# A change to a kernel

A Trainium2 kernel in raw Bass. Each change is traced through the code before it is run; then its result is given, and at the end why.

## The inputs

The reference program's inputs, by name, type and shape:

~~~text
x: float32 [8, 512, 256]
ctx_1024: float32 [8, 1601, 256]
L0_attn_past_kv: float32 [16, 16, 16]
L0_attn_W_qkv: float32 [256, 768]
L0_attn_gn_weight: float32 [16]
L0_attn_gn_bias: float32 [16]
L0_xattn_Wq: float32 [256, 256]
L0_xattn_bq: float32 [256]
L0_xattn_Wk: float32 [256, 256]
L0_xattn_bk: float32 [256]
L0_xattn_Wv: float32 [256, 256]
L0_xattn_bv: float32 [256]
L0_xattn_Wo: float32 [256, 256]
L0_xattn_bo: float32 [256]
L0_ffn_gate_w: float32 [8, 256]
L0_ffn_lb_bias: float32 [8]
L0_ffn_expert_gate_w: float32 [8, 128, 256]
L0_ffn_expert_up_w: float32 [8, 128, 256]
L0_ffn_expert_down_w: float32 [8, 256, 128]
L0_ffn_shared_gate_w: float32 [256, 256]
L0_ffn_shared_up_w: float32 [256, 256]
L0_ffn_shared_down_w: float32 [256, 256]
~~~

## The kernel

This version passes the check below. Parts that the changes do not touch are left out, as marked.

~~~python
from contextlib import ExitStack
import numpy as np
import concourse.bass as bass
from concourse import mybir
F32 = mybir.dt.float32
BF16 = mybir.dt.bfloat16
F32R = mybir.dt.float32r
ALU = mybir.AluOpType
ACT = mybir.ActivationFunctionType
AX = mybir.AxisListType
P = 128
B, T, D, H = 8, 512, 256, 16
HD = D // H
TT = T // P
KT = D // P
HT = P // HD
NT = B * TT
S = 1601
SC = -(-S // P)
# ... lines 20 to 23 left out
SPLIT_PASSES = ((1, 0), (0, 1), (0, 0))
# ... lines 25 to 34 left out
def retention(nc, x_all, ln2, io, cross_inputs):
    with ExitStack() as ctx:
        def sb(name, shape, dt=F32):
            return ctx.enter_context(nc.sbuf_tensor(name, shape, dt))
        def sem(name):
            return ctx.enter_context(nc.semaphore(name))
        ps = ctx.enter_context(nc.psum_tensor("r_ps", [P, 8, 512], F32))
        ident = sb("r_ident", [P, P])
# ... lines 43 to 56 left out
        xnT = [sb(f"r_xnT{part}", [P, KT, T], F32R) for part in ("_rounded", "_rest")]
# ... lines 58 to 81 left out
        x_loaded, consts = sem("x_loaded"), sem("r_consts")
        filled, drained_v, drained_a = sem("r_filled"), sem("r_drained_v"), sem("r_drained_a")
        rounded, chunk_stats = sem("r_rounded"), sem("r_chunk_stats")
# ... lines 85 to 94 left out
        def wait_drained(engine, b, upto):
# ... lines 96 to 99 left out
            if by_act:
                engine.wait_ge(drained_a, b * R_ACT + n)
            else:
                engine.wait_ge(drained_v, b * R_VEC + (KT + n))
        block = ctx.enter_context(nc.Block())
        @block.sync
        def _(sp):
            sp.dma_start(x_all[:, 0:TT, :], io["x"][0].rearrange("(n p) d -> p n d", p=P)).then_inc(x_loaded, 16)
            sp.dma_start(ident[:], io["ident"]).then_inc(ident_loaded, 16)
            sp.dma_start(wqkv[:], io["wqkv"].rearrange("(k p) n -> p k n", p=P)).then_inc(rw_loaded, 16)
            for t, name in ((kscale, "kscale"), (qdecay, "qdecay"), (headmask, "headmask"),
                            (blockmask, "blockmask"), (chunkdecay, "chunkdecay"), (meanw, "meanw"),
                            (decay, "decay"), (past, "past"), (gw, "gw"), (gb, "gb")):
                sp.dma_start(t[:], io[name]).then_inc(consts, 16)
            for b in range(1, B):
                sp.wait_ge(x_loaded, 16 * b)
                sp.dma_start(x_all[:, b * TT:(b + 1) * TT, :],
                             io["x"][b].rearrange("(n p) d -> p n d", p=P)).then_inc(x_loaded, 16)
            cross_inputs.load(sp, io)
        @block.tensor
        def _(pe):
# ... lines 121 to 142 left out
            def product(out_, lhs, rhs):
                for n, (l, r) in enumerate(SPLIT_PASSES):
                    for kk in range(KT):
                        m = pe.matmul(out_, lhs(l, kk), rhs(r, kk), start=n == 0 and kk == 0,
                                      stop=n == len(SPLIT_PASSES) - 1 and kk == KT - 1)
                return m
            def batch(b, last=False):
# ... lines 150 to 157 left out
                for part in range(2):
                    if part and not first:
                        stats(b - 1)
                    for f in range(KT):
                        product(ps[:, bank(), :],
                                lambda l, kk: w_parts[l][:, kk, part * D + f * P:part * D + (f + 1) * P],
                                lambda r, kk: xnT[r][:, kk, :]).then_inc(filled, 1)
                for c in range(TT):
# ... lines 166 to 168 left out
                    if c == 0:
                        pe.wait_ge(drained_a, b * R_ACT + 2 * KT)
# ... lines 171 to 173 left out
                def scores(c):
                    banks = [bank() for _ in range(TT)]
                    for f in range(KT):
                        if c == 0:
                            pe.wait_ge(q_wide, b * KT * HPAIR + (f + 1) * HPAIR)
                        for i, o in enumerate(banks):
                            rows = slice(32 * i, 32 * (i + 1))
# ... lines 181 to 227 left out
            pe.wait_ge(consts, 16 * NCONST)
# ... lines 229 to 236 left out
        def _(act):
# ... lines 238 to 243 left out
            def keep(b, k, dst):
                nc.scalar.activation(dst, read(b, k), ACT.Copy).then_inc(drained_a, 1)
            def widen(b, f):
                act.wait_ge(drained_a, b * R_ACT + (f + 1))
# ... lines 248 to 250 left out
            def round_rows(b, k):
                for f in range(KT):
                    nc.scalar.activation(xnT[0][:, f, :], read(b, k + f), ACT.Copy).then_inc(rounded, 1)
            def keep_out(b, k, c):
                nc.scalar.activation(rT[:, c].rearrange("p f t -> p (f t)"), read(b, k)[:, 0:D],
                                     ACT.Copy).then_inc(drained_a, 1)
# ... lines 257 to 279 left out
            nc.scalar.activation(w_parts[0][:], wqkv[:], ACT.Copy).then_inc(rw_rounded, 1)
            round_rows(0, -KT)
            act.wait_ge(consts, 16 * NCONST)
# ... lines 283 to 289 left out
        def _(pool):
# ... lines 291 to 293 left out
            nc.gpsimd.tensor_tensor(w_parts[1][:], wqkv[:], w_parts[0][:], ALU.subtract).then_inc(rw_split, 1)
            pool.wait_ge(consts, 16 * NCONST)
            def decay_q(b):
                pool.wait_ge(drained_a, b * R_ACT + KT)
# ... lines 298 to 301 left out
            def group_norm(b):
                pool.wait_ge(affine_ready, b + 1)
                nc.gpsimd.tensor_tensor(pool_carrier[:], ga[:], gbm[:], ALU.add)
                for f in range(KT):
                    nc.gpsimd.tensor_scalar(y[:, f, :].rearrange("p (c t) -> p c t", c=TT), rT[:, :, f, :], ga[:, f:f + 1], gbm[:, f:f + 1],
                                            ALU.mult, ALU.add).then_inc(y_ready, 1)
# ... lines 308 to 313 left out
        def _(dve):
# ... lines 315 to 322 left out
            def row_moments(b):
# ... lines 324 to 330 left out
                nc.vector.tensor_scalar(var[:], lmv[:, :, 1], EPS, None, ALU.add).then_inc(var_ready, 1)
# ... lines 332 to 341 left out
            def second_moments(b):
                for half in range(2):
                    dve.wait_ge(y_filled, b * 2 + (half + 1))
                    xb = x_all[:, bass.ds(b * TT + 2 * half, 2), :]
                    nc.vector.tensor_tensor(xb, xb, ps[:, Y_BANKS[half], :].rearrange("p (t d) -> p t d", t=2),
                                            ALU.add).then_inc(x1_ready, 1)
# ... lines 348 to 355 left out
            def batch_moments(chunks):
# ... lines 357 to 360 left out
                nc.vector.scalar_tensor_tensor(out=rs2[:, 1:2], in0=rmv[:, 0:1], scalar=rmv[:, 0:1],
                                               in1=rmv[:, 1:2], op0=ALU.mult, op1=ALU.add).then_inc(stats_ready, 1)
            def batch_variance(b):
# ... lines 364 to 367 left out
                nc.vector.tensor_copy(var[:], rmv[:, 1:2].broadcast_to([P, TT])).then_inc(var_ready, 1)
            def batch_affine(n):
# ... lines 370 to 373 left out
                nc.vector.tensor_tensor(gbm[:], gb[:], gbm[:], ALU.subtract).then_inc(affine_ready, 1)
            def keep_xnT(rows, f, o):
                dve.wait_ge(rounded, rows * KT + (f + 1))
                nc.vector.tensor_tensor(xnT[1][:, f, :], ps[:, o, :], xnT[0][:, f, :],
                                        ALU.subtract).then_inc(drained_v, 1)
            def batch(b, roots, first=False, last=False):
# ... lines 380 to 390 left out
                for c in range(TT):
                    o = item()
                    nc.vector.tensor_tensor(kd[:, c, :], ps[:, o, 0:D], kscale[:], ALU.mult)
                    nc.vector.tensor_copy(vz[:, c, :, 0:4:3, :], ps[:, o, D:2 * D].rearrange(
                        "p (h x d) -> p h x d", x=2, d=HD)).then_inc(drained_v, 1)
# ... lines 396 to 403 left out
                def states(c):
                    for f in range(KT):
# ... lines 406 to 409 left out
                        else:
                            link(nc.vector.tensor_tensor(stmp[:], ps[:, o, 0:P], blockmask[:], ALU.mult))
                            nc.vector.scalar_tensor_tensor(out=state[:, c + 1, f, :], in0=state[:, c, f, :],
                                                           scalar=chunkdecay[:, f:f + 1], in1=stmp[:],
                                                           op0=ALU.mult, op1=ALU.add).then_inc(drained_v, 1)
                            dve.wait_ge(drained_v, b * R_VEC + (KT + r_drains(False, k[0])))
                def output(c):
                    assert items[k[0]] == "out"
                    k[0] += 1
                    dve.wait_ge(drained_a, b * R_ACT + r_drains(True, k[0], items))
# ... lines 420 to 448 left out
            dve.wait_ge(consts, 16 * NCONST)
# ... lines 450 to 471 left out
G = 4
GH = H // G
# ... lines 474 to 476 left out
XR = NB * HD
MR = 2
ROWS = 64
PAIRS = GH // 2
FULL = S // 512
TAIL_AT = FULL * 512 - 1
TAIL = S - TAIL_AT
W_BANKS = 4
S_BANKS = 3
PIECE = 256
K_COLS = [(i * PIECE, w) for i, w in enumerate(widths(S, PIECE))]
Q_COLS = [(i * PIECE, w) for i, w in enumerate(widths(T, PIECE))]
NQ, NK = len(Q_COLS), len(K_COLS)
SPLITS = KT * NQ + KT * NK
WHOLE = 4
# ... lines 492 to 497 stand in the diff
    for pair in range(PAIRS):
        out += [("max", g, pair, half, t, i) for t in range(TT) for i in range(FULL) for half in range(2)]
        out += [("tails", g, pair, half) for half in range(2)]
    return out
def q_pieces():
    return [("q", f, i) for f in range(KT) for i in range(NQ)]
# ... lines 504 to 510 stand in the diff
        for c, item in zip(chunks, items):
            at[g][c].append(item)
    others = [c for c in range(SC) if c not in (NORM_CHUNK, SHIFT_CHUNK)]
    if prev:
        spread(0, (NORM_CHUNK, 4, 5, 7, 8), [("norm", G - 1), ("oT", 0), ("oT", 1), ("wo", 0), ("wo", 1)])
    for g in range(1, G):
        at[g][NORM_CHUNK].append(("norm", g - 1))
    for g in range(G):
        if g < G - 1 or following:
# ... lines 520 to 529 stand in the diff
    second = [[[] for _ in range(SC)] for _ in range(G)]
    early = 2 * 2 * AHEAD
    for g in range(G):
        if g < G - 1 or following:
            todo = maxima_items((g + 1) % G)
            if prev or g:
                todo = todo[early:]
            for c in range(SC - AHEAD):
                n = 2 * -(-len(todo) // (2 * (SC - AHEAD - c)))
                first[g][c] += todo[0:2]
                second[g][c] += todo[2:n]
                todo = todo[n:]
            assert not todo
        if g < G - 2 or following:
            todo = maxima_items((g + 2) % G)[:early]
            for c in range(SC - AHEAD, SC):
                first[g][c] += todo[0:2]
                second[g][c] += todo[2:4]
                todo = todo[4:]
    pieces = pieces_of(prev, following)
    return [[(first[g][c], pieces[g][c], second[g][c]) for c in range(SC)] for g in range(G)]
# ... lines 551 to 558 stand in the diff
    return out + [("shift", 0)]
def drains(items, by_act):
    return sum((item[0] in BY_ACT) == by_act for item in items)
PLANS = [work_of(b > 0, b < B - 1) for b in range(B)]
PROLOGUE = prologue_items()
END = [("norm", G - 1), ("oT", 0), ("oT", 1), ("wo", 0), ("wo", 1)]
# ... lines 565 to 567 left out
CHUNKS = SC * G
LEADER, TRAILER = -1, B
# ... lines 570 to 574 left out
def done(b, item):
    return NTH[index_of(b, item)]
def split_no(b, kind, f, i):
    if b == 0:
        ahead = {"q": NK + f * NQ, "k": f * (NK + KT * NQ)}
    else:
        ahead = {"q": f * NQ, "k": KT * NQ + f * NK}
    return b * SPLITS + ahead[kind] + i
class Stats:
    def __init__(self, nc, ctx):
        self.bst = ctx.enter_context(nc.sbuf_tensor("f_bst", [P, NT, 6], F32))
        self.mv = ctx.enter_context(nc.sbuf_tensor("f_mv", [P, NT, 2], F32))
        self.rows = (B - 1) * TT
class CrossInputs:
    def __init__(self, nc, ctx):
        def sb(name, shape):
            return ctx.enter_context(nc.sbuf_tensor(name, shape, F32))
# ... lines 592 to 601 stand in the diff
        self.consts, self.ctx_loaded = sem("x_consts"), sem("ctx_loaded")
        self.ones_set, self.zero_set, self.vst_set = sem("ones_set"), sem("zero_set"), sem("vst_set")
# ... lines 604 to 612 stand in the diff
        pool.memset(self.zero[:], 0.0).then_inc(self.zero_set, 1)
        pool.memset(self.ones(), 1.0).then_inc(self.ones_set, 1)
# ... lines 615 to 621 stand in the diff
            return ctx.enter_context(nc.sbuf_tensor(name, shape, dt))
        def sem(name):
# ... lines 624 to 641 stand in the diff
        xn, xnT = o_all, oT
        mx = sb("x_mx", [P, GH, TT, FULL + 1])
        mparts = sb("x_mparts", [P, TT, GH, MR], F32R)
        mrows = sb("x_mrows", [GH * MR, T], F32R)
        rden = sb("x_rden", [P, TT, GH])
        k_dram = nc.dram_tensor("k_parts", [B, KT, 2, P, S], F32, kind="Internal").ap()
        q_dram = nc.dram_tensor("q_parts", [B, KT, 2, P, T], F32, kind="Internal").ap()
        pv_zeroed, identr_ready, ones_loaded = sem("pv_zeroed"), sem("identr_ready"), sem("ones_loaded")
        ones_set, zero_set, vst_set = given.ones_set, given.zero_set, given.vst_set
        filled, drained_v, drained_a = sem("w_filled"), sem("w_drained_v"), sem("w_drained_a")
        s_filled, exp_done, pv_used = sem("s_filled"), sem("exp_done"), sem("pv_used")
        pv_evac = sem("pv_evac")
        xn_ready, m_loaded = sem("x_xn_ready"), sem("m_loaded")
# ... lines 655 to 660 stand in the diff
        MLOADS = 16 * GH
        KQ = 16 * 2 * NB * 2
        def split(engine, ops, dst, n, count, w):
            engine.wait_ge(drained_a, count)
            whole = rest[:, n % WHOLE, 0:w]
            ops.tensor_tensor(dst(0), whole, zero[:].broadcast_to([P, w]), ALU.add).then_inc(split_step, 1)
            engine.wait_ge(split_step, n + 1)
            ops.tensor_tensor(dst(1), whole, dst(0), ALU.subtract).then_inc(split_done, 1)
            engine.wait_ge(split_done, n + 1)
        def split_q(engine, ops, b, f, i, count):
# ... lines 671 to 694 stand in the diff
                    if "k" in which:
                        sp.wait_ge(k_spilled[f], b * 16 + 16)
                    if f == 0 and "q" in which:
                        sp.wait_ge(q_spilled, b * 16 + 16)
                for name, dst, src, parts in (("q", qst[g], q_dram, QPARTS), ("k", kst[g], k_dram, KPARTS)):
                    for half in range(2 if name in which else 0):
                        for n, part in enumerate(parts):
                            at = half * ROWS + n * HD
                            rows = src[b, f, part, lo:lo + GH * HD, :].rearrange("(j h d) c -> h d j c", h=2, d=HD)
                            sp.dma_start(dst[at:at + HD, :, :].bitcast(F32), rows[half]).then_inc(kq_loaded[g], 16)
            def attended(b, g):
                sp.wait_ge(s_filled, GH * (b * CHUNKS + (g + 1) * SC))
            def load_shift(g, count):
                sp.wait_ge(drained_a, count)
                for j in range(GH):
                    at = (j % 2) * ROWS + XR
                    sp.dma_start(qst[g][at:at + MR, j // 2, :].bitcast(F32),
                                 mrows[j * MR:(j + 1) * MR, :].bitcast(F32)).then_inc(m_loaded, 16)
            sp.wait_ge(ones_set, 1)
            for g in range(G):
                for half in range(2):
                    at = half * ROWS + XR
                    sp.dma_start(kst[g][at:at + MR, :, :].bitcast(F32), ones).then_inc(ones_loaded, 16)
            spill_k(0, 0)
            load_group(0, 0, "k")
            spill_q(0)
# ... lines 721 to 735 stand in the diff
                    load_group(b, G - 1)
                for g in range(G):
                    if following and g > 1:
                        attended(b, g - 1)
                        load_group(b + 1, g - 1)
                    if g < G - 1 or following:
                        load_shift((g + 1) % G, done(b, ("shift", (g + 1) % G)))
                    if following and g == 1:
                        spill_q(b + 1)
                        spill_k(b + 1, 0)
                        load_group(b + 1, 0)
                    if following and g == 2:
                        spill_k(b + 1, 1)
# ... lines 749 to 754 stand in the diff
                                 kst[g][rows, pair, TAIL_AT:S], start=True, stop=True)
            def fill(b, n, g=0):
                item = STREAM[n]
                kind = item[0]
                if n >= W_BANKS:
                    pe.wait_ge(drained_a if STREAM[n - W_BANKS][0] in BY_ACT else drained_v, NTH[n - W_BANKS])
                o = ps[:, WORK + n % W_BANKS, :]
                if kind == "xnT":
                    pe.wait_ge(xn_ready, b + 2)
                    for t in range(TT):
                        m = pe.transpose(o[:, t * P:(t + 1) * P], xn[:, t, item[1] * P:(item[1] + 1) * P], ident[:])
                elif kind == "q":
                    _, f, i = item
                    pe.wait_ge(drained_a, done(b, ("xnT", 1)))
                    c, w = Q_COLS[i]
                    for kk in range(KT):
                        m = pe.matmul(o[:, 0:w], wq[:, kk, f * P:(f + 1) * P], xnT[:, kk, c:c + w],
# ... lines 772 to 789 stand in the diff
                        pe.wait_ge(kq_loaded[mg], KQ * (1 if b < 0 else b + 1 + (mg <= g)))
                    rows = slice(half * ROWS, half * ROWS + XR)
                    m = pe.matmul(o, qst[mg][rows, pair, t * P:(t + 1) * P], kst[mg][rows, pair, i * 512:(i + 1) * 512],
                                  start=True, stop=True)
                elif kind == "tails":
                    _, mg, pair, half = item
# ... lines 796 to 802 left out
                elif kind == "shift":
                    pe.wait_ge(drained_v, done(b, ("tails", item[1], PAIRS - 1, 1)))
# ... lines 805 to 808 left out
                elif kind == "norm":
                    pe.wait_ge(pv_evac, b * G + g)
                    for t in range(TT):
                        m = pe.transpose(o[:, t * P:(t + 1) * P], ou[:, t * P:(t + 1) * P], ident[:])
                elif kind == "oT":
                    pe.wait_ge(drained_v, done(b, ("norm", G - 1)))
                    for t in range(TT):
                        m = pe.transpose(o[:, t * P:(t + 1) * P], o_all[:, t, item[1] * P:(item[1] + 1) * P],
                                         ident[:])
                elif kind == "wo":
                    pe.wait_ge(drained_a, done(b, ("oT", 1)))
                    for half in range(2):
                        t = 2 * item[1] + half
                        for kk in range(KT):
                            m = pe.matmul(o[:, half * D:(half + 1) * D], oT[:, kk, t * P:(t + 1) * P], wo[:, kk, :],
                                          start=kk == 0, stop=kk == KT - 1)
                m.then_inc(filled, 1)
            def values(b, g, q):
                if q == 0:
                    if b or g:
# ... lines 829 to 835 stand in the diff
                for j in range(GH):
                    slot = (GH * x + issued(j)) % (2 * GH)
                    m = pe.matmul(ps[32 * j:32 * j + HD + 1, PV, :], vst[g][0:w, q, j, :],
                                  probs[0:w, slot, :], start=q == 0, stop=q == SC - 1)
                m.then_inc(pv_used, 1)
            def issued(j):
                return 2 * (j // 2) + (1 - j % 2)
            def scores(b, g, c, pair):
                w = min(P, S - c * P)
                for h in (1, 0):
                    n = GH * (b * CHUNKS + g * SC + c) + issued(2 * pair + h)
                    if n >= S_BANKS:
                        pe.wait_ge(exp_done, n - S_BANKS + 1)
                    rows = slice(h * ROWS, h * ROWS + XR + MR)
                    pe.matmul(ps[0:w, n % S_BANKS, :], kst[g][rows, pair, c * P:c * P + w],
                              qst[g][rows, pair, :], start=True, stop=True).then_inc(s_filled, 1)
# ... lines 852 to 863 left out
            for b in range(B):
                for g in range(G):
                    pe.wait_ge(m_loaded, MLOADS * (b * G + g + 1))
                    for c in range(SC):
# ... lines 868 to 874 left out
                        elif b or g:
                            values(b - (g == 0), (g - 1) % G, SC - 1)
            values(B - 1, G - 1, SC - 1)
# ... lines 878 to 881 left out
        def _(act):
            def drain(b, n, g=0):
# ... lines 884 to 886 left out
                if kind == "q":
                    _, f, i = item
                    keep_whole(o, bq[:, f:f + 1], split_no(b + 1, "q", f, i), Q_COLS[i][1], n)
                elif kind == "k":
                    _, f, i = item
                    keep_whole(o, bk[:, f:f + 1], split_no(b + 1, "k", f, i), K_COLS[i][1], n)
# ... lines 893 to 902 stand in the diff
                    act.wait_ge(filled, n + 1)
                    nc.scalar.activation(xnT[:, item[1], :], o, ACT.Copy).then_inc(drained_a, 1)
                elif kind == "oT":
                    act.wait_ge(filled, n + 1)
                    nc.scalar.activation(oT[:, item[1], :], o, ACT.Copy).then_inc(drained_a, 1)
                elif kind == "shift":
                    if b >= 0:
                        act.wait_ge(m_loaded, (b * G + g + 1) * MLOADS)
                    act.wait_ge(filled, n + 1)
                    nc.scalar.activation(mrows[:], o[0:GH * MR, :], ACT.Copy).then_inc(drained_a, 1)
            def keep_whole(o, bias, i, w, n):
# ... lines 914 to 924 stand in the diff
            n = len(PROLOGUE)
            for b in range(B):
                for g in range(G):
                    for c in range(SC):
                        w = min(P, S - c * P)
                        for pair in range(2):
                            x = b * CHUNKS + g * SC + c
                            for s in range(GH * x + 2 * pair, GH * x + 2 * pair + 2):
# ... lines 933 to 935 left out
                                nc.scalar.activation(probs[0:w, s % (2 * GH), :], ps[0:w, s % S_BANKS, :],
                                                     ACT.Exp, scale=HD ** -0.5).then_inc(exp_done, 1)
                            if c == 1 and pair == 0 and (b or g):
                                if b and g == 0:
                                    act.wait_ge(drained_v, done(b - 1, ("norm", G - 2)))
                                elif b and g == 1:
                                    act.wait_ge(drained_v, done(b, ("norm", G - 1)))
                                elif g >= 2:
                                    act.wait_ge(drained_v, done(b, ("norm", g - 2)))
                                evacuate(b * G + g)
                            for item in [item for part in PLANS[b][g][c][2 * pair:2 * pair + 2] for item in part]:
# ... lines 947 to 949 left out
            act.wait_ge(drained_v, done(B - 1, ("norm", G - 2)))
            evacuate(B * G)
            for n in range(STARTS[-1], len(STREAM)):
                if STREAM[n][0] in BY_ACT:
                    drain(TRAILER, n)
# ... lines 955 to 967 stand in the diff
                nc.gpsimd.tensor_tensor(xb, xb, bo[:].unsqueeze(1).broadcast_to([P, TT, D]), ALU.add).then_inc(biased, 1)
# ... lines 969 to 979 stand in the diff
                if b:
# ... lines 981 to 993 stand in the diff
        @block.vector
        def _(dve):
            steps = [0]
            def link(ins):
                steps[0] += 1
                ins.then_inc(link_x, 1)
                dve.wait_ge(link_x, steps[0])
            def normalise(b):
                for t in range(TT):
                    row = b * TT + t
                    ins = nc.vector.tensor_scalar(xn[:, t, :], x_all[:, row, :], ln2[:, row, 0:1], ln2[:, row, 1:2],
                                                  ALU.subtract, ALU.mult)
                ins.then_inc(xn_ready, 1)
            def drain(b, n, g=0):
# ... lines 1008 to 1011 left out
                if kind == "max":
                    _, _, pair, half, t, i = item
                    nc.vector.tensor_reduce(out=mx[:, 2 * pair + half, t, i:i + 1], in_=o, axis=AX.X,
                                            op=ALU.max).then_inc(drained_v, 1)
                elif kind == "tails":
                    _, _, pair, half = item
# ... lines 1018 to 1024 left out
                elif kind == "norm":
                    lo = item[1] * GH * HD
                    if item[1] == 0 and b < B - 1:
                        dve.wait_ge(drained_a, done(b, ("xnT", 1)))
# ... lines 1029 to 1034 left out
                elif kind == "wo":
# ... lines 1036 to 1038 left out
                    nc.vector.tensor_tensor(xb, xb, o.rearrange("p (n d) -> p n d", n=2), ALU.add).then_inc(drained_v, 1)
            def shift_of(last, o, b, g):
# ... lines 1041 to 1044 left out
                if b >= 0:
                    dve.wait_ge(drained_a, done(b - 1, ("shift", 0)) if g == 0 else done(b, ("shift", g)))
                link(nc.vector.tensor_copy(mparts[:, :, :, 0], negm))
                nc.vector.tensor_tensor(mparts[:, :, :, 1], negm, mparts[:, :, :, 0],
                                        ALU.subtract).then_inc(drained_v, 1)
            def attended_moments():
                dve.wait_ge(drained_v, done(B - 1, ("wo", 1)))
                for t in range(stats.rows):
                    ins = nc.vector.bn_stats(stats.bst[:, t, :], x_all[:, t, :])
                link(ins)
# ... lines 1055 to 1060 stand in the diff
            dve.wait_ge(zero_set, 1)
            for n, item in enumerate(PROLOGUE):
                if item[0] == "q":
                    split_q(dve, nc.vector, 0, item[1], item[2], NTH[n])
                elif item[0] == "k" and item[1] == 0:
                    split_k(dve, nc.vector, 0, item[1], item[2], NTH[n])
                elif item[0] not in BY_ACT:
                    drain(LEADER, n)
            n = len(PROLOGUE)
            for b in range(B):
                for g in range(G):
                    for c in range(SC):
                        if g == 0 and c == 7 and b < B - 1:
                            dve.wait_ge(drained_a, done(b, ("oT", 1)) if b else done(LEADER, ("xnT", 1)))
                            normalise(b + 1)
                        for item in [item for part in PLANS[b][g][c] for item in part]:
# ... lines 1077 to 1107 left out
def feed_forward(nc, x_all, stats, io, out, rows):
    with ExitStack() as ctx:
        def sb(name, shape, dt=F32):
            return ctx.enter_context(nc.sbuf_tensor(name, shape, dt))
        def sem(name):
            return ctx.enter_context(nc.semaphore(name))
# ... lines 1114 to 1116 left out
        ident = sb("f_ident", [P, P])
# ... lines 1118 to 1133 left out
        shift = sb("f_shift", [P, NT])
        xn = sb("f_xn", [P, NT, D])
        xnT = sb("f_xnT", [P, KT, NT * P])
# ... lines 1137 to 1176 left out
        first_consts, consts, stored, link_f = sem("f_first_consts"), sem("f_consts"), sem("f_stored"), sem("f_link")
# ... lines 1178 to 1203 left out
        def at_least(engine, semaphore, count):
            if count > 0:
                engine.wait_ge(semaphore, count)
# ... lines 1207 to 1210 left out
        def wait_rows(engine, n):
            if n in BY_SCALAR:
                engine.wait_ge(xn_scaled, (BY_SCALAR.index(n) + 1) * TT)
            else:
                engine.wait_ge(xn_ready, by_vector.index(n) + 1)
        block = ctx.enter_context(nc.Block())
        @block.sync
        def _(sp):
            sp.dma_start(ident[:], io["ident"]).then_inc(first_consts, 16)
            sp.dma_start(gate_w[:], io["gate_w"].rearrange("(k p) n -> p k n", p=P)).then_inc(first_consts, 16)
            for t, name in ((lb, "lb"), (ones, "ones"), (upper, "upper"), (tile_at, "tile_at"), (tile_no, "tile_no"),
                            (place_no, "place_no"), (token_no, "token_no"), (token_tile, "token_tile")):
                sp.dma_start(t[:], io[name]).then_inc(consts, 16)
            for t, name in ((wg, "wg"), (wu, "wu")):
                sp.dma_start(t[:], io[name][:, E * P:].rearrange("(k p) n -> p k n", p=P)).then_inc(ws_loaded, 16)
            sp.dma_start(wd[:], io["wd"][E * P:].rearrange("(k p) n -> p k n", p=P)).then_inc(ws_loaded, 16)
            for n, name in enumerate(("wg", "wu")):
                sp.dma_start(egu[:, :, n, :], io[name][:, 0:E * P].rearrange("(k p) n -> p k n", p=P)).then_inc(w_loaded, 16)
            sp.dma_start(ed[:], io["wd"][0:E * P].rearrange("(k p) n -> p k n", p=P)).then_inc(w_loaded, 16)
# ... lines 1230 to 1247 left out
        def _(pe):
# ... lines 1249 to 1286 left out
            def gate_up(n, j):
                number = n * SH + j
                cols = slice(n * T, (n + 1) * T)
# ... lines 1290 to 1338 left out
            def turn_hid(q):
# ... lines 1340 to 1343 left out
                pe.transpose(ps[:, UP, 0:P], e_hid[:, q % 2, :], ident[:]).then_inc(eT_filled, 1)
# ... lines 1345 to 1362 left out
            pe.wait_ge(consts, 16 * NCONST)
# ... lines 1364 to 1374 left out
            at = {}
# ... lines 1376 to 1402 left out
        def _(act):
# ... lines 1404 to 1411 left out
            def keep_logitsT(h):
                act.wait_ge(logitsT_filled, h + 1)
                at_least(act, logits_filled, h)
                nc.scalar.activation(logitsT[:], ps[:, GATE, :], ACT.Copy).then_inc(logitsT_kept, 1)
            def keep_turned(n):
                for f in range(KT):
                    act.wait_ge(turned, n * KT + f + 1)
                    nc.scalar.activation(xnT[:, f, n * T:(n + 1) * T], ps[:, turn_bank(n) + f, :],
                                         ACT.Copy).then_inc(xnT_kept, 1)
# ... lines 1421 to 1428 left out
            def keep_xT(q):
                act.wait_ge(xT_filled, q + 1)
                at_least(act, gu_filled, q - 1)
                nc.scalar.activation(xT[:, q % 2, :], ps[:, MISC + q % 2, 0:D], ACT.Copy).then_inc(xT_kept, 1)
# ... lines 1433 to 1436 left out
            def keep_y(q):
# ... lines 1438 to 1441 left out
                nc.scalar.activation(yt[:, k % Y_SLOTS, i, :], ps[:, DOWN + q % 2, 0:D], ACT.Copy).then_inc(y_kept, 1)
# ... lines 1443 to 1469 left out
        def _(pool):
# ... lines 1471 to 1495 left out
        def _(dve):
# ... lines 1497 to 1508 left out
            def guard(n):
                nc.vector.tensor_scalar(mv[:, ROOTS[n], 1], mv[:, ROOTS[n], 1], EPS, None, ALU.add).then_inc(var_ready, 1)
# ... lines 1511 to 1534 left out
            def add_down(n):
                for half in range(2):
# ... lines 1537 to 1542 left out
                    nc.vector.tensor_tensor(xb, xb, ps[:, DOWN + half, :].rearrange("p (t d) -> p t d", t=2),
                                            ALU.add).then_inc(down_drained, 1)
# ... lines 1545 to 1724 left out
def build(nc, io, out, stage=3):
    with ExitStack() as ctx:
# ... lines 1727 to 1729 left out
        rows = Rows(nc)
# ... lines 1731 to 1737 left out
        else:
            with nc.semaphore("dbg") as dbg, nc.Block() as block:
                @block.sync
                def _(sp):
# ... lines 1742 to 1771 left out
def kernel(**inputs):
# ... lines 1773 to 1775 left out
    def rows(v):
# ... lines 1777 to 1801 left out
    io = {}
    for name in arrays:
        arrays[name] = np.ascontiguousarray(arrays[name])
        io[name] = nc.dram_tensor("in_" + name, arrays[name].shape,
# ... lines 1806 to 1810 left out
~~~

## The check

Each version is built for the chip and then run in the instruction-level simulator with its race detector on. The run must end, and the outputs must be finite and agree with the reference within bounds. A version can fail by a data race, a semaphore race, a deadlock, NaN or inf, wrong values, a read of memory that it has not written, or a refusal by the build. The simulator fills memory that was never written with NaN and refuses most reads of bytes that still belong to an earlier tile.

## Change 1, to the kernel above

~~~diff
--- before.py
+++ after.py
@@ -492,6 +492,9 @@
 AHEAD = 4
 NORM_CHUNK, SHIFT_CHUNK = 2, SC - 3
 NEGM_AT = 320
+V_IN_K = SC - 8
+PLACES = 3
+V_ORDER = list(range(V_IN_K, SC)) + list(range(V_IN_K))
 BY_ACT = ("xnT", "q", "k", "v", "shift", "oT")
 def maxima_items(g):
     out = []
@@ -504,7 +507,7 @@
 def k_pieces(f):
     return [("k", f, i) for i in range(NK)]
 def v_pieces():
-    return [("v", c) for c in range(SC)]
+    return [("v", c) for c in V_ORDER]
 def pieces_of(prev, following):
     at = [[[] for _ in range(SC)] for _ in range(G)]
     def spread(g, chunks, items):
@@ -520,10 +523,10 @@
             at[g][SHIFT_CHUNK].append(("shift", (g + 1) % G))
     if following:
         q, k, v = q_pieces(), [k_pieces(f) for f in range(KT)], v_pieces()
-        spread(0, (6, 9, 11, 12), [v[0], ("xnT", 0), ("xnT", 1), q[0]])
-        spread(1, others, q[1:4] + k[0] + v[1:2])
-        spread(2, others, k[1] + v[2:6])
-        spread(3, others, v[6:13])
+        spread(0, (9, 11, 12), [("xnT", 0), ("xnT", 1), q[0]])
+        spread(1, others, q[1:4] + k[0])
+        spread(2, others, k[1] + v[0:4])
+        spread(3, others, v[4:13])
     return at
 def work_of(prev, following):
     first = [[[] for _ in range(SC)] for _ in range(G)]
@@ -551,8 +554,9 @@
 def order(plan):
     return [item for group in plan for chunk in group for part in chunk for item in part]
 def prologue_items():
-    out = k_pieces(0) + [("xnT", f) for f in range(KT)] + q_pieces() + v_pieces()
-    todo, late = maxima_items(0), k_pieces(1)
+    v = v_pieces()
+    out = k_pieces(0) + [("xnT", f) for f in range(KT)] + q_pieces() + k_pieces(1) + v[:SC - V_IN_K]
+    todo, late = maxima_items(0), v[SC - V_IN_K:]
     while todo:
         out += todo[:6] + late[:1]
         todo, late = todo[6:], late[1:]
@@ -592,10 +596,11 @@
         def sem(name):
             return ctx.enter_context(nc.semaphore(name))
         self.ident = sb("x_ident", [P, P])
-        self.wq, self.wk, self.wv, self.wo = (sb("x_w" + n, [P, KT, D]) for n in "qkvo")
+        self.wq, self.wo = (sb("x_w" + n, [P, KT, D]) for n in "qo")
         self.bq, self.bk = sb("x_bq", [P, KT]), sb("x_bk", [P, KT])
         self.bv, self.bo = sb("x_bv", [P, D]), sb("x_bo", [P, D])
-        self.ctxT = sb("x_ctxT", [P, KT, S])
+        self.kp = sb("x_kp", [P, KT, S])
+        self.rest = sb("x_rest", [P, WHOLE, PIECE])
         self.vst = [sb(f"x_vst{g}", [P, SC, GH, HD + 1]) for g in range(G)]
         self.probs = sb("x_probs", [P, 2 * GH, T])
         self.zero = sb("x_zero", [P, 1])
@@ -604,9 +609,11 @@
     def load(self, sp, io):
         for t, name in ((self.ident, "ident"), (self.bq, "bq"), (self.bk, "bk"), (self.bv, "bv"), (self.bo, "bo")):
             sp.dma_start(t[:], io[name]).then_inc(self.consts, 16)
-        for t, name in ((self.wq, "wq"), (self.wk, "wk"), (self.wv, "wv"), (self.wo, "wo")):
-            sp.dma_start(t[:], io[name].rearrange("(k p) n -> p k n", p=P)).then_inc(self.consts, 16)
+        for t, name in ((self.wq[:], "wq"), (self.whole(0), "wk"), (self.whole(1), "wv"), (self.wo[:], "wo")):
+            sp.dma_start(t, io[name].rearrange("(k p) n -> p k n", p=P)).then_inc(self.consts, 16)
         self.load_ctx(sp, io, 0)
+    def whole(self, n):
+        return self.rest[:, KT * n:KT * (n + 1), :]
     def ones(self):
         return self.probs[0:MR].rearrange("p s t -> p (s t)")[:, 0:PAIRS * S].rearrange("p (j c) -> p j c", j=PAIRS)
     def preset(self, pool):
@@ -615,7 +622,7 @@
         for v in self.vst:
             pool.memset(v[:], 1.0).then_inc(self.vst_set, 1)
     def load_ctx(self, sp, io, b):
-        sp.dma_start(self.ctxT[:], io["ctxT"][b].rearrange("(k p) c -> p k c", p=P)).then_inc(self.ctx_loaded, 16)
+        sp.dma_start(self.kp[:], io["ctxT"][b].rearrange("(k p) c -> p k c", p=P)).then_inc(self.ctx_loaded, 16)
 def cross_attention(nc, x_all, ln2, io, given, stats):
     with ExitStack() as ctx:
         def sb(name, shape, dt=F32):
@@ -624,18 +631,19 @@
             return ctx.enter_context(nc.semaphore(name))
         ps = ctx.enter_context(nc.psum_tensor("x_ps", [P, 8, 512], F32))
         PV, WORK = S_BANKS, S_BANKS + 1
-        ident, ctxT = given.ident, given.ctxT
-        wq, wk, wv, wo = given.wq, given.wk, given.wv, given.wo
+        ident, kp, rest = given.ident, given.kp, given.rest
+        ctx_parts, wk_parts, wv_parts = ([sb(f"x_{name}_{part}", [P, KT, n], F32R) for part in ("rounded", "left")]
+                                         for name, n in (("ctx", S), ("wk", D), ("wv", D)))
+        wq, wo = given.wq, given.wo
         bq, bk, bv, bo = given.bq, given.bk, given.bv, given.bo
         consts, ctx_loaded = given.consts, given.ctx_loaded
         identr = sb("x_identr", [P, P], F32R)
         kst = [sb(f"x_kst{g}", [P, PAIRS, S], F32R) for g in range(G)]
         qst = [sb(f"x_qst{g}", [P, PAIRS, T], F32R) for g in range(G)]
-        v_all = sb("x_v_all", [P, SC, D])
-        kp = sb("x_kp", [P, 2, S], F32R)
         vst, probs, zero, ones = given.vst, given.probs, given.zero, given.ones()
-        qp = sb("x_qp", [P, KT, 2, T], F32R)
-        rest = sb("x_rest", [P, WHOLE, PIECE])
+        qp = sb("x_qp", [P, KT, 2, T])
+        v_in_k = kp[:].rearrange("p j c -> p (j c)")[:, 0:V_IN_K * D].rearrange("p (c d) -> p c d", d=D)
+        v_in_q = qp[:].rearrange("p k j t -> p (k j t)").rearrange("p (c d) -> p c d", d=D)
         ou = sb("x_ou", [P, T])
         o_all = sb("x_o_all", [P, TT, D])
         oT = sb("x_oT", [P, KT, T])
@@ -655,6 +663,8 @@
         split_step, split_done = sem("split_step"), sem("split_done")
         q_spilled, k_spilled = sem("q_spilled"), [sem(f"k_spilled{f}") for f in range(KT)]
         v_ready, biased = sem("v_ready"), sem("biased")
+        w_rounded, w_split = sem("xw_rounded"), sem("xw_split")
+        ctx_rounded, ctx_split = sem("ctx_rounded"), sem("ctx_split")
         kq_loaded = [sem(f"kq_loaded{g}") for g in range(G)]
         link_x = sem("x_link")
         NCONST = 9
@@ -671,24 +681,24 @@
             if b:
                 engine.wait_ge(q_spilled, b * 16)
             c, w = Q_COLS[i]
-            split(engine, ops, lambda j: qp[:, f, j, c:c + w], split_no(b, "q", f, i), count, w)
+            split(engine, ops, lambda j: qp[:, f, j, c:c + w].bitcast(F32R), split_no(b, "q", f, i), count, w)
         def split_k(engine, ops, b, f, i, count):
             c, w = K_COLS[i]
             if f:
                 engine.wait_ge(k_spilled[0], b * 16 + 16)
-            elif b:
-                engine.wait_ge(k_spilled[1], b * 16)
-            split(engine, ops, lambda j: kp[:, j, c:c + w], split_no(b, "k", f, i), count, w)
+            else:
+                engine.wait_ge(ctx_split, (b + 1) * NK)
+            split(engine, ops, lambda j: kp[:, j, c:c + w].bitcast(F32R), split_no(b, "k", f, i), count, w)
         block = ctx.enter_context(nc.Block())
         @block.sync
         def _(sp):
             def spill_q(b):
                 sp.wait_ge(split_done, split_no(b, "q", KT - 1, NQ - 1) + 1)
                 sp.dma_start(q_dram[b].rearrange("k j p t -> p (k j) t"),
-                             qp[:].bitcast(F32).rearrange("p k j t -> p (k j) t")).then_inc(q_spilled, 16)
+                             qp[:].rearrange("p k j t -> p (k j) t")).then_inc(q_spilled, 16)
             def spill_k(b, f):
                 sp.wait_ge(split_done, split_no(b, "k", f, NK - 1) + 1)
-                sp.dma_start(k_dram[b, f].rearrange("j p t -> p j t"), kp[:].bitcast(F32)).then_inc(k_spilled[f], 16)
+                sp.dma_start(k_dram[b, f].rearrange("j p t -> p j t"), kp[:]).then_inc(k_spilled[f], 16)
             def load_group(b, g, which="qk"):
                 f, lo = g // 2, (g % 2) * GH * HD
                 if lo == 0:
@@ -721,15 +731,13 @@
             load_group(0, 0, "q")
             load_group(0, 1)
             spill_k(0, 1)
-            load_shift(0, done(LEADER, ("shift", 0)))
             load_group(0, 2)
             load_group(0, 3)
+            load_shift(0, done(LEADER, ("shift", 0)))
             for b in range(B):
                 following = b < B - 1
                 if following:
-                    sp.wait_ge(drained_a, done(b - 1, ("v", SC - 1)))
-                    if b == 0:
-                        sp.wait_ge(drained_a, done(LEADER, ("k", KT - 1, NK - 1)))
+                    sp.wait_ge(v_ready, (b + 1) * PLACES * G)
                     given.load_ctx(sp, io, b + 1)
                 if b:
                     attended(b - 1, G - 1)
@@ -749,6 +757,13 @@
         @block.tensor
         def _(pe):
             pe.wait_ge(consts, 16 * NCONST)
+            pe.wait_ge(w_split, 2)
+            def product(out_, lhs, rhs):
+                for n, (l, r) in enumerate(SPLIT_PASSES):
+                    for kk in range(KT):
+                        m = pe.matmul(out_, lhs(l, kk), rhs(r, kk), start=n == 0 and kk == 0,
+                                      stop=n == len(SPLIT_PASSES) - 1 and kk == KT - 1)
+                return m
             def tail(o, g, pair, half, t):
                 rows = slice(half * ROWS, half * ROWS + XR)
                 return pe.matmul(o[:, t * TAIL:(t + 1) * TAIL], qst[g][rows, pair, t * P:(t + 1) * P],
@@ -772,18 +787,16 @@
                                       start=kk == 0, stop=kk == KT - 1)
                 elif kind == "k":
                     _, f, i = item
-                    pe.wait_ge(ctx_loaded, (b + 2) * 16)
                     c, w = K_COLS[i]
-                    for kk in range(KT):
-                        m = pe.matmul(o[:, 0:w], wk[:, kk, f * P:(f + 1) * P], ctxT[:, kk, c:c + w],
-                                      start=kk == 0, stop=kk == KT - 1)
+                    pe.wait_ge(ctx_split, (b + 1) * NK + i + 1)
+                    m = product(o[:, 0:w + w % 2], lambda l, kk: wk_parts[l][:, kk, f * P:(f + 1) * P],
+                                lambda r, kk: ctx_parts[r][:, kk, c - w % 2:c + w])
                 elif kind == "v":
                     c = item[1]
                     w = min(P, S - c * P)
-                    pe.wait_ge(ctx_loaded, (b + 2) * 16)
-                    for kk in range(KT):
-                        m = pe.matmul(o[0:w, 0:D], ctxT[:, kk, c * P:c * P + w], wv[:, kk, :],
-                                      start=kk == 0, stop=kk == KT - 1)
+                    pe.wait_ge(ctx_split, (b + 1) * NK + c * P // PIECE + 1)
+                    m = product(o[0:w, 0:D], lambda l, kk: ctx_parts[l][:, kk, c * P:c * P + w],
+                                lambda r, kk: wv_parts[r][:, kk, :])
                 elif kind == "max":
                     _, mg, pair, half, t, i = item
                     if (pair, half, t, i) == (0, 0, 0, 0):
@@ -829,7 +842,7 @@
                         pe.wait_ge(pv_evac, b * G + g)
                     else:
                         pe.wait_ge(pv_zeroed, 1)
-                    pe.wait_ge(v_ready, b * 2 * G + 2 * (g + 1))
+                    pe.wait_ge(v_ready, b * PLACES * G + PLACES * (g + 1))
                 x = b * CHUNKS + g * SC + q
                 pe.wait_ge(exp_done, GH * (x + 1))
                 w = min(P, S - q * P)
@@ -893,10 +906,14 @@
                 elif kind == "v":
                     c = item[1]
                     w = min(P, S - c * P)
-                    if c == 0 and b >= 0:
-                        act.wait_ge(v_ready, (b + 1) * 2 * G)
+                    if c < V_IN_K:
+                        act.wait_ge(k_spilled[KT - 1], (b + 2) * 16)
+                        whole = v_in_k[0:w, c, :]
+                    else:
+                        act.wait_ge(q_spilled, (b + 2) * 16)
+                        whole = v_in_q[0:w, c - V_IN_K, :]
                     act.wait_ge(filled, n + 1)
-                    nc.scalar.activation(v_all[0:w, c, :], o[0:w, 0:D], ACT.Copy).then_inc(drained_a, 1)
+                    nc.scalar.activation(whole, o[0:w, 0:D], ACT.Copy).then_inc(drained_a, 1)
                 elif kind == "xnT":
                     if b > 0:
                         act.wait_ge(drained_v, done(b, ("wo", 1)))
@@ -914,11 +931,18 @@
                 if i >= WHOLE:
                     act.wait_ge(split_done, i - WHOLE + 1)
                 act.wait_ge(filled, n + 1)
-                nc.scalar.activation(rest[:, i % WHOLE, 0:w], o[:, 0:w], ACT.Identity, bias=bias).then_inc(drained_a, 1)
+                nc.scalar.activation(rest[:, i % WHOLE, 0:w], o[:, w % 2:w % 2 + w], ACT.Identity,
+                                     bias=bias).then_inc(drained_a, 1)
             def evacuate(group):
                 act.wait_ge(pv_used, group * SC)
                 nc.scalar.activation(ou[:], ps[:, PV, :], ACT.Copy).then_inc(pv_evac, 1)
             act.wait_ge(consts, 16 * NCONST)
+            for n, parts in enumerate((wk_parts, wv_parts)):
+                nc.scalar.activation(parts[0][:], given.whole(n), ACT.Copy).then_inc(w_rounded, 1)
+            act.wait_ge(ctx_loaded, 16)
+            for c, w in K_COLS:
+                nc.scalar.activation(ctx_parts[0][:, :, c:c + w], kp[:, :, c:c + w], ACT.Copy).then_inc(ctx_rounded, 1)
+            act.wait_ge(w_split, 2)
             for n in range(len(PROLOGUE)):
                 if STREAM[n][0] in BY_ACT:
                     drain(LEADER, n)
@@ -955,13 +979,25 @@
         @block.gpsimd
         def _(pool):
             def place_v(g):
-                for rows, lo, hi in ((P, 0, SC - 1), (S - (SC - 1) * P, SC - 1, SC)):
+                for rows, lo, hi, whole in ((P, 0, V_IN_K, v_in_k), (P, V_IN_K, SC - 1, v_in_q),
+                                            (S - (SC - 1) * P, SC - 1, SC, v_in_q)):
+                    at = lo if whole is v_in_k else lo - V_IN_K
                     cols = slice(g * GH * HD, (g + 1) * GH * HD)
                     nc.gpsimd.tensor_tensor(
                         vst[g][0:rows, lo:hi, :, 0:HD],
-                        v_all[0:rows, lo:hi, cols].rearrange("p c (j d) -> p c j d", d=HD),
+                        whole[0:rows, at:at + hi - lo, cols].rearrange("p c (j d) -> p c j d", d=HD),
                         bv[0:rows, cols].rearrange("p (j d) -> p j d", d=HD).unsqueeze(1).broadcast_to(
                             [rows, hi - lo, GH, HD]), ALU.add).then_inc(v_ready, 1)
+            def split_ctx(b):
+                pool.wait_ge(ctx_loaded, (b + 1) * 16)
+                pool.wait_ge(drained_a, done(b - 2, ("v", V_ORDER[-1])))
+                for i, (c, w) in enumerate(K_COLS):
+                    whole = kp[:, :, c:c + w]
+                    rounded, left = (part[:, :, c:c + w] for part in ctx_parts)
+                    nc.gpsimd.tensor_tensor(rounded, whole, zero[:].unsqueeze(2).broadcast_to([P, KT, w]),
+                                            ALU.add).then_inc(ctx_rounded, 1)
+                    pool.wait_ge(ctx_rounded, b * NK + i + 1)
+                    nc.gpsimd.tensor_tensor(left, whole, rounded, ALU.subtract).then_inc(ctx_split, 1)
             def add_bias(b):
                 pool.wait_ge(xn_ready, b + 1)
                 xb = x_all[:, b * TT:(b + 1) * TT, :]
@@ -969,11 +1005,11 @@
             pool.wait_ge(zero_set, 1)
             pool.wait_ge(vst_set, G)
             pool.wait_ge(consts, 16 * NCONST)
-            pool.wait_ge(drained_a, done(LEADER, ("v", SC - 1)))
-            place_v(0)
+            pool.wait_ge(split_done, split_no(0, "k", 1, 0))
             for item in k_pieces(1):
                 split_k(pool, nc.gpsimd, 0, item[1], item[2], done(LEADER, item))
-            for g in range(1, G):
+            pool.wait_ge(drained_a, done(LEADER, ("v", V_ORDER[-1])))
+            for g in range(G):
                 place_v(g)
             add_bias(0)
             for b in range(B):
@@ -981,13 +1017,14 @@
                     pool.wait_ge(pv_used, b * CHUNKS)
                     place_v(G - 1)
                 if b < B - 1:
+                    split_ctx(b + 1)
                     for item in q_pieces() + k_pieces(0) + k_pieces(1):
                         if item[0] == "q":
                             split_q(pool, nc.gpsimd, b + 1, item[1], item[2], done(b, item))
                         else:
                             split_k(pool, nc.gpsimd, b + 1, item[1], item[2], done(b, item))
                     add_bias(b + 1)
-                    pool.wait_ge(drained_a, done(b, ("v", SC - 1)))
+                    pool.wait_ge(drained_a, done(b, ("v", V_ORDER[-1])))
                     for g in range(G - 1):
                         pool.wait_ge(pv_used, b * CHUNKS + SC * (g + 1))
                         place_v(g)
@@ -1055,6 +1092,13 @@
                 for t in range(stats.rows):
                     nc.vector.bn_aggr(stats.mv[:, t, :], stats.bst[:, t, :])
             dve.wait_ge(consts, 16 * NCONST)
+            for n, parts in enumerate((wk_parts, wv_parts)):
+                dve.wait_ge(w_rounded, n + 1)
+                nc.vector.tensor_tensor(parts[1][:], given.whole(n), parts[0][:], ALU.subtract).then_inc(w_split, 1)
+            for i, (c, w) in enumerate(K_COLS):
+                dve.wait_ge(ctx_rounded, i + 1)
+                nc.vector.tensor_tensor(ctx_parts[1][:, :, c:c + w], kp[:, :, c:c + w], ctx_parts[0][:, :, c:c + w],
+                                        ALU.subtract).then_inc(ctx_split, 1)
             normalise(0)
             nc.vector.memset(ps[:, PV, :], 0.0).then_inc(pv_zeroed, 1)
             nc.vector.tensor_copy(identr[:], ident[:]).then_inc(identr_ready, 1)
~~~

### Trace

1. Hunks in order.
 - Constants: `V_IN_K = SC - 8`, `PLACES = 3`, `V_ORDER`.
 - `v_pieces` and `spread`: new order and chunks for the v items.
 - `prologue_items`: k1 moves before v; five v items go among the maxima.
 - `CrossInputs`: `wk`, `wv`, `ctxT` go; `kp` receives the context; `rest` receives wk and wv.
 - Cross tensors: `ctx_parts`, `wk_parts`, `wv_parts` added, `v_all` dropped, `v_in_k`/`v_in_q` are views of `kp`/`qp`.
 - Semaphores: `w_rounded`, `w_split`, `ctx_rounded`, `ctx_split`.
 - `split_q`/`split_k`: bitcasts, and a new wait for f=0.
 - SP: `load_shift` moved later, `load_ctx` waits on `v_ready`.
 - PE: `product` for k and v, `v_ready` threshold.
 - ACT: v drain, odd-width k drain, rounding prelude.
 - Pool: `place_v` in three parts, `split_ctx`, startup order.
 - DVE: splits of weights and context.

2. Shapes. SC=13, so `V_IN_K`=5 and `V_ORDER` = 5..12, 0..4. `v_in_k` needs 5*256=1280 of `kp`'s 3202 elements. `v_in_q` is 2*2*512=2048 = 8*256, chunks 5..12 at slots 0..7. `place_v` covers 0:5 from k, 5:12 at 0:7, and 12:13 at 7:8 with 65 rows. Rows 65..127 of slot 7 are neither written nor read by v. `whole(n)` is [P,2,256], matching wk as "p k n". The constant DMAs still number 5+4=9, equal to `NCONST`.

3. Space. Removed: 12808 (`ctxT`) + 4096 (wk, wv) + 13312 (`v_all`) = 30216. Added: 25616 + 8192 = 33808. `kp` and `rest` only move. The retention-time reserve is unchanged: minus 4096 plus 4096. Cross total in bytes:
 - x_all 32768, ln2 256, stats 1024: 34048.
 - given: ident 512, wq/wo 4096, biases 2064, kp 12808, rest 4096, vst 14144, probs 16384, zero 4: 54108, running 88156.
 - identr 512, kst 51232, qst 16384: 156284.
 - parts 33808, qp 8192: 198284.
 - ou 2048, o_all 4096, oT 4096, mx/mparts/mrows/rden 2496: 211020.
 The Trainium skill's SBUF page gives 224 KiB minus 16 KiB of scratch, about 208 KiB. That leaves about 1,800 before padding. `Rows(nc)` and a few build lines are left out; `Rows` takes no `ctx`, and nothing printed shows it holding SBUF. The printed lines fit, narrowly.

4. Odd width. K_COLS has six pieces of 256 and one (1536, 65). PE computes `o[:, 0:66]` from column 1535, and ACT reads `o[:, 1:66]`, which is columns 1536..1600. Column 1535 is piece 5; the wait for i=6 is `ctx_split` ≥ 7, so it is split already. The tail matmul uses the same 1535/66 range in fp32r. The v product for chunk 12 has a 65-column stationary operand, as `scores` already has, and an even moving width of 256.

5. Is weight data in `rest` overwritten too early? ACT rounds both weights, DVE waits `w_rounded` ≥ n+1 and subtracts, and ACT waits `w_split` ≥ 2 before the first `drain`. PE waits on it also. Both readers are finished before `keep_whole` writes `rest`.

6. Is the context in `kp` overwritten too early at b=0? ACT rounds seven pieces, DVE subtracts after each `ctx_rounded` ≥ i+1, and `split_k` with f=0 waits `ctx_split` ≥ 7. ACT's reads precede those increments. The closing line is `engine.wait_ge(ctx_split, (b + 1) * NK)`.

7. Prologue. The stream is k0 (7), xnT (2), q (4), k1 (7), v 5..12, then maxima in nine groups of up to six with v 0..4 after the first five. Split numbers: k0 0..6, q 7..10, k1 11..17, matching the drain order on ACT. Pool's `split_done` ≥ 11 lets DVE's increments finish before its own; `split_step` is therefore single-valued too. k1 splits wait `k_spilled[0]` ≥ 16, which SP issues first. ACT's v drain waits `q_spilled` ≥ 16 (needs split 10), and later `k_spilled[1]` ≥ 16 (needs split 17, all drained before v). SP does not reach a wait on a maximum before `spill_k(0, 1)`. No cycle forms. The moved `load_shift` follows two group loads that depend only on spills.

8. Steady state, SP. At b=1 it waits `v_ready` ≥ 24 before `load_group(1, 3)`. The initial 12, plus 9 at the end of Pool's b=0, plus 3 from `place_v(3)` at b=1 give 24. That last one needs `pv_used` ≥ 52. Can PE finish batch 0's last values while SP stands there? It needs `m_loaded` for (1,0), issued by SP at b=0, g=3, and group 0 of batch 1, loaded at b=0, g=1. Maxima near its start concern group 1, loaded at b=0, g=2. Group 3 is wanted only later. PE therefore reaches `values(0, 3, 12)` and SP is released. Some PE lines there are left out, but the printed waits permit it.

9. Overwrites by the DMA into `kp`: `v_ready` at 12(b+1) means Pool has completed every read of both views. The v 0..4 writes were preceded by `k_spilled[1]`, so the spill has finished reading too. Could `split_q` write `qp` under Pool's own `place_v`? `split_ctx` first waits `ctx_loaded`, which follows SP's `v_ready` wait; completion, not mere issue, orders them, so the Q7 warning is met.

10. `ctx_parts` reuse: `split_ctx(b)` waits `done(b - 2, ("v", V_ORDER[-1]))`; for b=1 that is the leader's v 4. This item comes after all k and the other v, so PE has read everything. Within it, `pool.wait_ge(ctx_rounded, b * NK + i + 1)` orders the subtract. PE's label-0 k item waits 7+i+1, which matches. Increments move from DVE to Pool only after all earlier waits have passed.

11. ACT drains in steady state. v 5..8 fall in g=2 and wait `q_spilled`, spilled at SP's g=1 after shift 2 (drained in g=1). v 0..4 fall in g=3 and wait `k_spilled[1]`, spilled at SP's g=2 after shift 3 (g=2) and k1 (g=2). Each dependency lies earlier in the plan. The removed `v_ready` wait on ACT is covered: `q_spilled` at (b+2)*16 implies Pool split the new q after all placements.

12. `place_v` increments three times per group; PE waits 3*(b*G+g+1), and every group is placed in order 0,1,2,3. `vst` reuse keeps its `pv_used` waits. New F32R writes on ACT, DVE and Pool are SBUF to SBUF, and the bitcasts retain element size. GpSimd touches no PSUM.

13. The riskiest new access is the context DMA into `kp` while it still carries v; `sp.wait_ge(v_ready, (b + 1) * PLACES * G)` closes it. The remaining exposure is the narrow space margin and the left-out allocations. The forecast is a pass.

Verdict before the run: it passes the check (chance of passing: 80 in 100).

### Result

The version passed the check. It also gave the right result on a Trainium2 chip.

## Why change 1 passed

A near version failed with a semaphore race:

~~~text
SemaphoreRace: Pool (I-20248) increments semaphore 142:split_step from 11 to 12 and is not ordered after DVE (I-21431)'s wait for it >= 9, which can be met by DVE (I-21429) (incremented it to 9) and also by this update: on hardware the wait may pass after either.
~~~

From that version to this one:

~~~diff
--- before.py
+++ after.py
@@ -1006,4 +1006,5 @@
             pool.wait_ge(vst_set, G)
             pool.wait_ge(consts, 16 * NCONST)
+            pool.wait_ge(split_done, split_no(0, "k", 1, 0))
             for item in k_pieces(1):
                 split_k(pool, nc.gpsimd, 0, item[1], item[2], done(LEADER, item))
~~~

The change could most easily break where two engines share `split_step` and `split_done`. DVE makes splits 0..10 (k0 is 0..6, q is 7..10) and Pool makes 11..17. Both increment the same counters, and each waits for its own n+1.

One line keeps the engines apart: `pool.wait_ge(split_done, split_no(0, "k", 1, 0))`. Its value is 1*(7+2*2) = 11, so Pool starts only after DVE's split 10 is done.

The near version lacks only that line. There Pool's first k1 split waited for `drained_a` and for `k_spilled[0]`, which needs only `split_done` at 7. The message names Pool raising `split_step` from 11 to 12 with no order after DVE's wait for 9, the wait of q split 8.

The kernel before the change placed k1 among the maxima. PE's `fill` of a k1 item waits for the drain of item n - `W_BANKS`, a maximum that DVE drains after its q splits. Moving `k_pieces(1)` ahead of the maxima removed that protection.

The rule, from the message, is that an increment ordered neither after another engine's wait on that semaphore nor after the increments that the wait counted may satisfy it. By the same rule a too-early DVE subtract is possible on the chip in the near version. No chip run of that version is shown.

The trace in hindsight. Step 7 decided it: it numbered k0 0..6, q 7..10, k1 11..17, and closed the shared counters with the wait for 11, naming `split_step` as well. It did not say that the old k1 position had supplied this order. The byte total of 211020 against about 208 KiB recounts correctly. Step 3 leaned on unseen lines for `Rows(nc)` and padding, and step 8 on left-out PE lines. The pass settles that the build fits and that the run ends without deadlock.

To carry over. When work items are moved earlier in a stream and two engines increment one semaphore in turn, check that the second engine still waits for the first engine's last increment. The old position may have supplied that order through bank-reuse waits.
